# Four-layer graph neural network with edge sorting and attention sums

A Trainium2 kernel in Tile, and a series of changes to it. Each change is traced through the code, then its result is given.

The kernel ranks the edges by 128-node block, once by source and once by destination, and scatters their records by indirect DMA into the DRAM tables `R0` and `R1`, padded so that each group of 512 records belongs to one block. Each layer then loops over the groups: GpSimd gathers neighbour rows, VectorE builds a one-hot matrix, and four accumulating TensorE matmuls form the group's part of the block's sum in a PSUM tile of tag G. VectorE adds that tile into the block's row of `acc` (or of `A` in the last layer), with the block number held in a register. The last layer is a softmax over edges with a running maximum in `top`; `scores(g + 1)` is traced before `sums_of` of group g. PSUM tiles come from five tags with 2, 1, 2, 2 and 1 slots, which are the eight banks, and Tile derives all waits from the accesses to each tile.

## The inputs

The reference program's inputs, by name, type and shape:

~~~text
x: float32 [3125, 64]
src: int32 [103125]
dst: int32 [103125]
edge_attr_32: float32 [103125, 32]
edge_attr_64: float32 [103125, 64]
edge_weight: float32 [103125]
edge_weight_n2: float32 [103125]
L0_gnn_W: float32 [64, 64]
L0_gnn_b: float32 [64]
L0_gnn_deg_coeff: float32 [2]
L0_gnn_coeff_param: float32 [3]
L0_gnn_scale_param: float32 [1]
L1_gnn_We: float32 [32, 64]
L1_gnn_be: float32 [64]
L1_gnn_W1: float32 [64, 64]
L1_gnn_b1: float32 [64]
L1_gnn_W2: float32 [64, 64]
L1_gnn_b2: float32 [64]
L1_gnn_eps_gin: float32 []
L1_gnn_gamma: float32 [64]
L1_gnn_beta: float32 [64]
L2_gnn_node_ln_w: float32 [64]
L2_gnn_node_ln_b: float32 [64]
L2_gnn_node_W: float32 [32, 64]
L2_gnn_node_b: float32 [32]
L2_gnn_edge_ln_w: float32 [64]
L2_gnn_edge_ln_b: float32 [64]
L2_gnn_edge_W: float32 [32, 64]
L2_gnn_edge_b: float32 [32]
L2_gnn_red_ln_w: float32 [64]
L2_gnn_red_ln_b: float32 [64]
L2_gnn_red_W: float32 [64, 64]
L2_gnn_red_b: float32 [64]
L3_gnn_W_l: float32 [64, 384]
L3_gnn_W_r: float32 [64, 384]
L3_gnn_att: float32 [6, 64]
L3_gnn_bias: float32 [64]
~~~

## The kernel

This version passes the check below.

~~~python
import math
from contextlib import ExitStack
import concourse.bass as bass
import concourse.tile as tile
from concourse import mybir
from concourse.masks import make_identity
from concourse._compat import with_exitstack
F32 = mybir.dt.float32
I32 = mybir.dt.int32
AF = mybir.ActivationFunctionType
OP = mybir.AluOpType
AX = mybir.AxisListType
P = 128
N = 3125
D = 64
H = 6
NB = 25
NP = NB * P
E = 103125
CE = 806
EP = CE * P
TG = 4
GS = TG * P
NG0 = (EP + NB * (GS - 1)) // GS
NG1 = (EP + NP + NB * (GS - 1)) // GS
NT0, NT1 = NG0 * TG, NG1 * TG
CL = CE + NB
RW = 68
BIG = 1e30
@with_exitstack
def tile_gnn_stack(ctx: ExitStack, tc: tile.TileContext, a, out: bass.AP):
    nc = tc.nc
    V, S, G, T = nc.vector, nc.scalar, nc.gpsimd, nc.tensor
    const = ctx.enter_context(tc.tile_pool(name="const", bufs=1))
    node = ctx.enter_context(tc.tile_pool(name="node", bufs=1))
    small = ctx.enter_context(tc.tile_pool(name="small", bufs=2))
    dram = ctx.enter_context(tc.tile_pool(name="dram", bufs=1, space=bass.MemoryType.DRAM))
    psum = ctx.enter_context(tc.tile_pool(name="psum", bufs=2, space=bass.MemoryType.PSUM))
    BUFS = {"T": 2, "A": 1, "B": 2, "C": 2, "G": 1}
    def ps(tag, shape):
        return psum.tile(shape, F32, tag=tag, name="ps_" + tag, bufs=BUFS[tag])
    ident = const.tile([P, P], F32, name="ident")
    make_identity(nc, ident)
    iota1 = const.tile([P, P], F32, name="iota1")
    G.iota(iota1, pattern=[[1, P]], base=1, channel_multiplier=0, allow_small_or_imprecise_dtypes=True)
    iotap1 = const.tile([P, 1], F32, name="iotap1")
    G.iota(iotap1, pattern=[[0, 1]], base=1, channel_multiplier=1, allow_small_or_imprecise_dtypes=True)
    tri = const.tile([P, P], F32, name="tri")
    V.tensor_scalar(tri, iota1, iotap1, None, op0=OP.is_gt)
    ones = const.tile([P, P], F32, name="ones")
    V.memset(ones, 1.0)
    eps5 = const.tile([P, 1], F32, name="eps5")
    V.memset(eps5, 1e-5)
    nbig = const.tile([P, 1], F32, name="nbig")
    V.memset(nbig, -BIG)
    one1 = const.tile([P, 1], F32, name="one1")
    V.memset(one1, 1.0)
    zero1 = const.tile([P, 1], F32, name="zero1")
    V.memset(zero1, 0.0)
    def load(name, shape, src=None):
        t = const.tile(shape, F32, name="w_" + name)
        nc.sync.dma_start(t, a[name] if src is None else src)
        return t
    def over_partitions(name, n):
        ap = a[name]
        return load(name + "_b", [P, n], bass.AP(tensor=ap.tensor, offset=ap.offset, ap=[[0, P], [1, n]]))
    def column(name, n):
        return load(name + "_c", [n, 1], a[name].rearrange("(d o) -> d o", o=1))
    def affine(name_w, name_b, k, m):
        t = const.tile([k + 1, m], F32, name="aug_" + name_w)
        nc.sync.dma_start(t[0:k, :], a[name_w])
        nc.sync.dma_start(t[k:k + 1, :], a[name_b].rearrange("(o d) -> o d", o=1))
        return t
    def blocks_of(nb, per=8):
        return [(b, min(per, nb - b)) for b in range(0, nb, per)]
    def folded(name, m):
        w = load(name + "_W", [m, D])
        wt_ps = ps("A", [D, m])
        T.transpose(wt_ps, w, ident[0:m, 0:m])
        wt = const.tile([D, m], F32, name="wt_" + name)
        V.tensor_copy(wt, wt_ps)
        bcol = column(name + "_ln_b", D)
        bw = small.tile([D, P], F32, name="bw")
        V.tensor_copy(bw, bcol.to_broadcast([D, P]))
        b_ps = ps("B", [P, m])
        T.matmul(b_ps, lhsT=bw, rhs=wt, start=True, stop=True)
        bias = over_partitions(name + "_b", m)
        fb = const.tile([P, m], F32, name="fb_" + name)
        V.tensor_add(fb, b_ps, bias)
        wcol = column(name + "_ln_w", D)
        V.tensor_scalar(wt, wt, wcol, None, op0=OP.mult)
        return wt, fb
    def twice(wt, m, name):
        t = const.tile([P, 2, m], F32, name=name)
        V.memset(t, 0.0)
        V.tensor_copy(t[0:D, 0, :], wt)
        V.tensor_copy(t[D:P, 1, :], wt)
        return t
    def with_row(wt, fb, m, name):
        t = const.tile([D + 1, m], F32, name=name)
        V.tensor_copy(t[0:D, :], wt)
        V.tensor_copy(t[D:D + 1, :], fb[0:1, :])
        return t
    W0 = affine("L0_gnn_W", "L0_gnn_b", D, D)
    We = affine("L1_gnn_We", "L1_gnn_be", 32, D)
    W1 = load("L1_gnn_W1", [D, D])
    b1 = column("L1_gnn_b1", D)
    W2 = affine("L1_gnn_W2", "L1_gnn_b2", D, D)
    gamma = over_partitions("L1_gnn_gamma", D)
    beta = over_partitions("L1_gnn_beta", D)
    epsg = over_partitions("L1_gnn_eps_gin", 1)
    ewt, efb = folded("L2_gnn_edge", 32)
    ew2 = twice(ewt, 32, "ew2")
    nwt, nfb = folded("L2_gnn_node", 32)
    NW = with_row(nwt, nfb, 32, "NW")
    rwt, rfb = folded("L2_gnn_red", D)
    RWT = with_row(rwt, rfb, D, "RWT")
    rw2 = twice(rwt, D, "rw2")
    rrow = const.tile([1, TG, D], F32, name="rrow")
    for t in range(TG):
        V.tensor_copy(rrow[:, t, :], rfb[0:1, :])
    bias3 = over_partitions("L3_gnn_bias", D)
    def softplus(t, shape, pool):
        y = pool.tile(shape, F32, name="sp_y")
        u = pool.tile(shape, F32, name="sp_u")
        d = pool.tile(shape, F32, name="sp_d")
        z = pool.tile(shape, F32, name="sp_z")
        V.tensor_scalar(y, t, -1.0, None, op0=OP.mult)
        V.tensor_tensor(y, y, t, OP.min)
        S.activation(y, y, AF.Exp)
        V.tensor_scalar(u, y, 1.0, None, op0=OP.add)
        V.tensor_scalar(d, u, 1.0, None, op0=OP.subtract)
        S.activation(u, u, AF.Ln)
        V.tensor_scalar(z, d, 0.0, None, op0=OP.is_equal)
        V.tensor_add(d, d, z)
        V.tensor_add(u, u, z)
        V.reciprocal(d, d)
        V.tensor_mul(u, u, d)
        V.tensor_mul(u, u, y)
        V.scalar_tensor_tensor(t, t, 0.0, u, op0=OP.max, op1=OP.add)
    coef = over_partitions("L0_gnn_coeff_param", 3)
    cmax = small.tile([P, 1], F32, name="cmax")
    V.reduce_max(cmax, coef, AX.X)
    V.tensor_scalar(coef, coef, cmax, None, op0=OP.subtract)
    S.activation(coef, coef, AF.Exp)
    csum = small.tile([P, 1], F32, name="csum")
    V.reduce_sum(csum, coef, AX.X)
    V.reciprocal(csum, csum)
    V.tensor_scalar(coef, coef, csum, None, op0=OP.mult)
    scale0 = over_partitions("L0_gnn_scale_param", 1)
    softplus(scale0, [P, 1], small)
    degc = over_partitions("L0_gnn_deg_coeff", 2)
    Wcat = const.tile([P, H * D], F32, name="Wcat")
    nc.sync.dma_start(Wcat[0:D, :], a["L3_gnn_W_r"])
    nc.sync.dma_start(Wcat[D:P, :], a["L3_gnn_W_l"])
    WlS = const.tile([P, 3, D], F32, name="WlS")
    wl4 = a["L3_gnn_W_l"].rearrange("i (c s f) -> s i c f", c=3, s=2)
    att = const.tile([P, 3, H], F32, name="att")
    V.memset(att, 0.0)
    for s in range(2):
        nc.sync.dma_start(WlS[s * D:(s + 1) * D], wl4[s])
        for c in range(3):
            h = 2 * c + s
            nc.sync.dma_start(att[s * D:(s + 1) * D, c, h:h + 1], a["L3_gnn_att"][h].rearrange("(f o) -> f o", o=1))
    vatt = const.tile([P, H], F32, name="vatt")
    v_ps = ps("B", [P, H])
    for c in range(3):
        wt_ps = ps("T", [P, P])
        T.transpose(wt_ps, Wcat[:, c * P:(c + 1) * P], ident)
        wct = small.tile([P, P], F32, name="wct")
        V.tensor_copy(wct, wt_ps)
        T.matmul(v_ps, lhsT=wct, rhs=att[:, c, :], start=c == 0, stop=c == 2)
    V.tensor_scalar(vatt, v_ps, 0.2, None, op0=OP.mult)
    V.tensor_scalar(att, att, 0.8, None, op0=OP.mult)
    sel = const.tile([H, H, P], F32, name="sel")
    V.tensor_copy(sel, ident[0:H, 0:H][:, :, None].to_broadcast([H, H, P]))
    x = node.tile([P, NB, D], F32, name="x")
    nc.sync.dma_start(x, a["x"].rearrange("(b p) d -> p b d", p=P))
    h = node.tile([P, NB, D], F32, name="h")
    u = node.tile([P, NB, D], F32, name="u")
    wide = node.tile([P, NB, D + 1], F32, name="wide")
    acc = node.tile([P, NB, D + 1], F32, name="acc")
    xT = node.tile([D + 1, NP], F32, name="xT")
    V.memset(xT[D:D + 1, :], 1.0)
    def flat(t):
        return t.rearrange("p b d -> p (b d)")
    def normalized(dst, src, pool, nb=NB):
        st = pool.tile([P, 2, nb], F32, name="ln_st")
        sq = pool.tile([P, nb, D], F32, name="ln_sq")
        V.reduce_sum(st[:, 0, :], src, AX.X)
        V.tensor_scalar(st[:, 0, :], st[:, 0, :], 1.0 / D, None, op0=OP.mult)
        V.tensor_sub(dst, src, st[:, 0, :][:, :, None].to_broadcast([P, nb, D]))
        S.activation(sq, dst, AF.Square)
        V.reduce_sum(st[:, 1, :], sq, AX.X)
        S.activation(st[:, 1, :], st[:, 1, :], AF.Sqrt, bias=eps5, scale=1.0 / D)
        V.reciprocal(st[:, 1, :], st[:, 1, :])
        V.tensor_mul(dst, dst, st[:, 1, :][:, :, None].to_broadcast([P, nb, D]))
    def pre_norm():
        with tc.tile_pool(name="ln", bufs=1) as pool:
            normalized(h, x, pool)
        V.tensor_scalar(flat(h), flat(h), 0.0, None, op0=OP.max)
    def transposed(src):
        for b0, n in blocks_of(NB, 4):
            p = ps("T", [D, 4, P])
            for i in range(n):
                T.transpose(p[:, i, :], src[:, b0 + i, :], ident)
            S.copy(xT[0:D, b0 * P:(b0 + n) * P], p[:, 0:n, :].rearrange("d b n -> d (b n)"))
    def linear(lhs, w, m, use):
        for b0, n in blocks_of(NB):
            p = ps("A", [P, 8, m])
            for i in range(n):
                T.matmul(p[:, i, :], lhsT=lhs[:, (b0 + i) * P:(b0 + i + 1) * P], rhs=w, start=True, stop=True)
            use(p[:, 0:n, :], b0, n)
    def leaky(dst, src_ps, slope, shape):
        t = small.tile(shape, F32, name="leaky")
        S.activation(t, src_ps, AF.Copy, scale=slope)
        V.tensor_tensor(dst, src_ps, t, OP.max)
    R0 = dram.tile([NT0 * P, 4], F32, name="R0")
    R1 = dram.tile([NT1 * P, RW], F32, name="R1")
    zw = NT1 // 16 * RW
    assert NT1 % 16 == 0 and NT0 * 4 <= zw
    blk0 = const.tile([1, NG0], I32, name="blk0")
    blk1 = const.tile([1, NG1], I32, name="blk1")
    def ranked(blk, C, NG, pool, row, blk_row):
        rank = pool.tile([P, C], F32, name="rank")
        cnt = pool.tile([P, NB], F32, name="cnt")
        for k in range(NB):
            mask = pool.tile([P, C], F32, name="mask")
            pre = pool.tile([P, C], F32, name="pre")
            V.tensor_scalar(mask, blk, float(k), None, op0=OP.is_equal)
            V.tensor_tensor_scan(pre, onesc[:, 0:C], mask, 0.0, op0=OP.mult, op1=OP.add)
            V.tensor_copy(cnt[:, k:k + 1], pre[:, C - 1:C])
            if k == 0:
                V.tensor_mul(rank, mask, pre)
            else:
                V.tensor_mul(pre, mask, pre)
                V.tensor_add(rank, rank, pre)
        before = ps("A", [P, NB])
        T.matmul(before, lhsT=tri, rhs=cnt, start=True, stop=True)
        total = ps("B", [P, NB])
        T.matmul(total, lhsT=ones, rhs=cnt, start=True, stop=True)
        whole = pool.tile([P, NB], I32, name="whole")
        V.tensor_scalar(whole, total, float(GS - 1), None, op0=OP.add)
        V.tensor_scalar(whole, whole, 9, 9, op0=OP.arith_shift_right, op1=OP.logical_shift_left)
        wholef = pool.tile([P, NB], F32, name="wholef")
        V.tensor_copy(wholef, whole)
        end = pool.tile([P, NB], F32, name="end")
        V.tensor_tensor_scan(end, onesc[:, 0:NB], wholef, 0.0, op0=OP.mult, op1=OP.add)
        off = pool.tile([P, NB], F32, name="off")
        V.tensor_sub(off, end, wholef)
        V.tensor_add(off, off, before)
        V.tensor_scalar(off, off, -1.0, None, op0=OP.add)
        for k in range(NB):
            mask = pool.tile([P, C], F32, name="mask")
            V.tensor_scalar(mask, blk, float(k), off[:, k:k + 1], op0=OP.is_equal, op1=OP.mult)
            V.tensor_add(rank, rank, mask)
        pos = pool.tile([P, C], I32, name="pos")
        hi = pool.tile([P, C], I32, name="hi")
        V.tensor_copy(pos, rank)
        V.tensor_scalar(hi, pos, 7, None, op0=OP.arith_shift_right)
        V.tensor_scalar(pos, pos, P - 1, None, op0=OP.bitwise_and)
        V.scalar_tensor_tensor(row, pos, float(NG * TG), hi, op0=OP.mult, op1=OP.add)
        first = pool.tile([1, NG], F32, name="first")
        G.iota(first, pattern=[[GS, NG]], base=0, channel_multiplier=0, allow_small_or_imprecise_dtypes=True)
        bk = pool.tile([1, NG], F32, name="bk")
        V.memset(bk, 0.0)
        for k in range(NB - 1):
            V.scalar_tensor_tensor(bk, first, end[0:1, k:k + 1], bk, op0=OP.is_ge, op1=OP.add)
        V.tensor_copy(blk_row, bk)
    def scatter(dst, rows, c, rec, group):
        s = G.indirect_dma_start(out=dst, out_offset=bass.IndirectOffsetOnAxis(ap=rows[:, c:c + 1], axis=0),
                                 in_=rec, in_offset=None)
        tc.declare_no_dep(s.ins, group=group, reason="each edge has a row of its own")
        tc.add_to_no_dep_group(group, s.ins)
    def gather(dst, table, idx, c):
        G.indirect_dma_start(out=dst, out_offset=None, in_=table,
                             in_offset=bass.IndirectOffsetOnAxis(ap=idx[:, c:c + 1], axis=0))
    with tc.tile_pool(name="sort", bufs=1) as sp:
        rows0 = sp.tile([P, CE], I32, name="rows0")
        rows1 = sp.tile([P, CL], I32, name="rows1")
        rec0 = sp.tile([P, CE, 4], F32, name="rec0")
        srcf = sp.tile([P, CE], F32, name="srcf")
        dstl = sp.tile([P, CE], F32, name="dstl")
        with tc.tile_pool(name="rank", bufs=1) as rp:
            zero = rp.tile([P, zw], F32, name="zero")
            G.memset(zero, 0.0)
            nc.sync.dma_start(R0.rearrange("(p j) w -> p (j w)", p=P), zero[:, 0:NT0 * 4])
            r1 = R1.rearrange("(p j) w -> p (j w)", p=P)
            for i in range(16):
                nc.sync.dma_start(r1[:, i * zw:(i + 1) * zw], zero)
            onesc = rp.tile([P, CL], F32, name="onesc")
            V.memset(onesc, 1.0)
            srci = rp.tile([P, CE], I32, name="srci")
            dsti = rp.tile([P, CE], I32, name="dsti")
            nc.sync.dma_start(srci, a["src"].rearrange("(p c) -> p c", p=P))
            nc.sync.dma_start(dsti, a["dst"].rearrange("(p c) -> p c", p=P))
            ew = rp.tile([P, CE], F32, name="ew")
            dg = rp.tile([P, CE], F32, name="dg")
            nc.sync.dma_start(ew, a["edge_weight"].rearrange("(p c) -> p c", p=P))
            nc.sync.dma_start(dg, a["edge_weight_n2"].rearrange("(p c) -> p c", p=P))
            V.tensor_copy(srcf, srci)
            V.tensor_copy(rec0[:, :, 1], dsti)
            loc = rp.tile([P, CE], I32, name="loc")
            blk = rp.tile([P, CL], F32, name="blk")
            V.tensor_scalar(loc, srci, P - 1, None, op0=OP.bitwise_and)
            V.tensor_scalar(rec0[:, :, 0], loc, 1.0, None, op0=OP.add)
            V.tensor_scalar(loc, srci, 7, None, op0=OP.arith_shift_right)
            V.tensor_copy(blk[:, 0:CE], loc)
            V.tensor_scalar(dg, dg, degc[:, 0:1], degc[:, 1:2], op0=OP.mult, op1=OP.add)
            softplus(dg, [P, CE], rp)
            V.tensor_mul(ew, ew, dg)
            V.tensor_tensor(dg, srcf, rec0[:, :, 1], OP.not_equal)
            V.tensor_mul(rec0[:, :, 2], ew, dg)
            V.memset(rec0[:, :, 3], 0.0)
            ranked(blk[:, 0:CE], CE, NG0, rp, rows0, blk0)
            for c in range(CE):
                scatter(R0, rows0, c, rec0[:, c, :], "r0")
            blk = rp.tile([P, CL], F32, name="blk")
            V.tensor_scalar(loc, dsti, P - 1, None, op0=OP.bitwise_and)
            V.tensor_scalar(dstl, loc, 1.0, None, op0=OP.add)
            V.tensor_scalar(loc, dsti, 7, None, op0=OP.arith_shift_right)
            V.tensor_copy(blk[:, 0:CE], loc)
            G.iota(blk[:, CE:CL], pattern=[[1, NB]], base=0, channel_multiplier=0,
                   allow_small_or_imprecise_dtypes=True)
            ranked(blk, CL, NG1, rp, rows1, blk1)
        pre_norm()
        transposed(h)
        def use0(p, b0, n):
            S.copy(wide[:, b0:b0 + n, 0:D], p)
        linear(xT, W0, D, use0)
        S.activation(u, wide[:, :, 0:D], AF.Square)
        nrm = node.tile([P, NB], F32, name="nrm")
        V.reduce_sum(nrm, u, AX.X)
        S.activation(wide[:, :, D], nrm, AF.Sqrt)
        tab0 = dram.tile([NP, D + 1], F32, name="tab0")
        nc.sync.dma_start(tab0.rearrange("(b p) w -> p b w", p=P), wide)
        with tc.tile_pool(name="rec", bufs=2) as cp:
            rec = cp.tile([P, NB, RW], F32, name="rec")
            V.memset(rec, 0.0)
            G.iota(rec[:, :, 0], pattern=[[P, NB]], base=0, channel_multiplier=1,
                   allow_small_or_imprecise_dtypes=True)
            V.tensor_copy(rec[:, :, 2], iotap1.to_broadcast([P, NB]))
            for j in range(NB):
                scatter(R1, rows1, CE + j, rec[:, j, :], "r1")
            CK = 26
            ea32 = a["edge_attr_32"].rearrange("(p c) d -> p c d", p=P)
            ea64 = a["edge_attr_64"].rearrange("(p c) d -> p c d", p=P)
            for c0 in range(0, CE, CK):
                rec = cp.tile([P, CK, RW], F32, name="rec")
                ez = cp.tile([P, CK, D], F32, name="ez")
                zn = cp.tile([P, CK, D], F32, name="zn")
                nc.sync.dma_start(rec[:, :, 3:35], ea32[:, c0:c0 + CK, :])
                nc.sync.dma_start(ez, ea64[:, c0:c0 + CK, :])
                V.tensor_copy(rec[:, :, 0], srcf[:, c0:c0 + CK])
                V.tensor_copy(rec[:, :, 1], dstl[:, c0:c0 + CK])
                V.tensor_copy(rec[:, :, 2], dstl[:, c0:c0 + CK])
                V.memset(rec[:, :, 35], 1.0)
                normalized(zn, ez, cp, CK)
                znT = cp.tile([P, CK // 2, P], F32, name="znT")
                for i0 in range(0, CK // 2, 4):
                    n = min(4, CK // 2 - i0)
                    p = ps("T", [P, 4, P])
                    for i in range(n):
                        j = 2 * (i0 + i)
                        T.transpose(p[:, i, :], zn[:, j:j + 2, :].rearrange("p c d -> p (c d)"), ident)
                    S.copy(znT[:, i0:i0 + n, :], p[:, 0:n, :])
                for i0 in range(0, CK, 16):
                    n = min(16, CK - i0)
                    p = ps("A", [P, 16, 32])
                    for i in range(0, n, 2):
                        T.matmul(p[:, i:i + 2, :], lhsT=znT[:, (i0 + i) // 2, :], rhs=ew2, start=True, stop=True)
                    t = cp.tile([P, 16, 32], F32, name="het")[:, 0:n, :]
                    V.tensor_add(t, p[:, 0:n, :], efb[:, None, :].to_broadcast([P, n, 32]))
                    V.scalar_tensor_tensor(rec[:, i0:i0 + n, 36:68], t, 0.01, t, op0=OP.mult, op1=OP.max)
                for j in range(CK):
                    scatter(R1, rows1, c0 + j, rec[:, j, :], "r1")
    meta = ctx.enter_context(tc.tile_pool(name="meta", bufs=1))
    def one_hot(local, g):
        oh = work.tile([P, TG, P], F32, name="oh")
        V.tensor_tensor(oh, iota1[:, None, :].to_broadcast([P, TG, P]),
                        local[:, TG * g:TG * g + TG][:, :, None].to_broadcast([P, TG, P]), OP.is_equal)
        return oh
    def one_hot_t(oh):
        p = ps("T", [P, TG * P])
        for t in range(TG):
            T.transpose(p[:, t * P:(t + 1) * P], oh[:, t, :], ident)
        oht = work.tile([P, TG * P], F32, name="oht")
        S.copy(oht, p)
        return oht, p
    AHEAD = 4
    nosync = mybir.DependencyInfo(mybir.DependencyClass.NoSync, mybir.DependencyReason.SCHED_ONLY)
    done = []
    def block_of(row, g):
        ins, vals = nc.values_load_multi_w_load_instructions(
            row[0:1, g:g + 1], engines=[mybir.EngineType.DVE], min_val=0, max_val=NB - 1,
            skip_runtime_bounds_check_because="a count over the first NB - 1 blocks")
        if len(done) >= AHEAD:
            for i in ins:
                tc.add_manual_dep(i.ins, done[-AHEAD].ins.name, nosync, reason="few registers at once")
        return vals[0]
    def at(t, b):
        return t[:, bass.ds(b, 1)]
    def segment_sum(oh, msg, m, b):
        p = ps("G", [P, m])
        for t in range(TG):
            T.matmul(p, lhsT=oh[:, t, :], rhs=msg[:, t, :], start=t == 0, stop=t == TG - 1)
        dst = at(acc, b)[:, :, 0:m].rearrange("p a d -> p (a d)")
        done.append(V.tensor_add(dst, dst, p))
    with tc.tile_pool(name="m0", bufs=1) as mp, tc.tile_pool(name="work0", bufs=4) as work:
        r0 = mp.tile([P, NT0, 4], F32, name="r0")
        nc.sync.dma_start(r0, R0.rearrange("(p j) w -> p j w", p=P))
        other = mp.tile([P, NT0], I32, name="other")
        V.tensor_copy(other, r0[:, :, 1])
        V.memset(acc, 0.0)
        for g in range(NG0):
            wc = work.tile([P, TG, D + 1], F32, name="gath")
            for t in range(TG):
                gather(wc[:, t, :], tab0, other, TG * g + t)
            b = block_of(blk0, g)
            stage = work.tile([P, D + 1], F32, name="stage")
            V.tensor_copy(stage, at(wide, b).rearrange("p a d -> p (a d)"))
            oh = one_hot(r0[:, :, 0], g)
            oht, _ = one_hot_t(oh)
            wr = ps("A", [P, TG, D + 1])
            for t in range(TG):
                T.matmul(wr[:, t, :], lhsT=oht[:, t * P:(t + 1) * P], rhs=stage, start=True, stop=True)
            msg = work.tile([P, TG, D], F32, name="msg")
            V.tensor_mul(msg, wr[:, :, 0:D], wc[:, :, 0:D])
            q = work.tile([P, 3, TG], F32, name="q")
            V.reduce_sum(q[:, 0, :], msg, AX.X)
            V.tensor_mul(q[:, 1, :], wr[:, :, D], wc[:, :, D])
            V.tensor_scalar(q[:, 1, :], q[:, 1, :], 1e-8, None, op0=OP.max)
            V.reciprocal(q[:, 1, :], q[:, 1, :])
            V.tensor_mul(q[:, 0, :], q[:, 0, :], q[:, 1, :])
            V.tensor_scalar(q[:, 1, :], q[:, 0, :], 0.0, coef[:, 0:1], op0=OP.max, op1=OP.mult)
            V.tensor_scalar(q[:, 2, :], q[:, 0, :], 0.0, coef[:, 1:2], op0=OP.min, op1=OP.mult)
            V.tensor_add(q[:, 0, :], q[:, 1, :], q[:, 2, :])
            V.tensor_mul(q[:, 0, :], q[:, 0, :], r0[:, TG * g:TG * g + TG, 2])
            V.tensor_mul(msg, wc[:, :, 0:D], q[:, 0, :][:, :, None].to_broadcast([P, TG, D]))
            segment_sum(oh, msg, D, b)
    V.scalar_tensor_tensor(u, wide[:, :, 0:D], coef[:, 2:3], acc[:, :, 0:D], op0=OP.mult, op1=OP.add)
    V.scalar_tensor_tensor(flat(x), flat(u), scale0, flat(x), op0=OP.mult, op1=OP.add)
    srcs = meta.tile([P, NT1], I32, name="srcs")
    loc12 = meta.tile([P, NT1], F32, name="loc12")
    loc3 = meta.tile([P, NT1], F32, name="loc3")
    r1 = R1.rearrange("(p j) w -> p j w", p=P)
    def table(name, t, w):
        d = dram.tile([NP, w], F32, name=name)
        nc.sync.dma_start(d.rearrange("(b p) w -> p b w", p=P), t)
        return d
    def records(g):
        r = work.tile([P, 2 * TG, RW], F32, name="recs")
        nc.sync.dma_start(r, r1[:, TG * g:TG * (g + 2), :])
        return r
    pre_norm()
    tab1 = table("tab1", h, D)
    V.memset(acc, 0.0)
    with tc.tile_pool(name="work1", bufs=4) as work:
        for g in range(NG1):
            if g % 2 == 0:
                r = records(g)
                now = slice(TG * g, TG * (g + 2))
                V.tensor_copy(srcs[:, now], r[:, :, 0])
                V.tensor_copy(loc12[:, now], r[:, :, 1])
                V.tensor_copy(loc3[:, now], r[:, :, 2])
            j0 = TG * (g % 2)
            hs = work.tile([P, TG, D], F32, name="gath")
            for t in range(TG):
                gather(hs[:, t, :], tab1, srcs, TG * g + t)
            b = block_of(blk1, g)
            oh = one_hot(loc12, g)
            p = ps("T", [33, TG, P])
            for t in range(TG):
                T.transpose(p[:, t, :], r[:, j0 + t, 3:36], ident)
            eaT = work.tile([33, TG, P], F32, name="eaT")
            S.copy(eaT, p)
            m = ps("A", [P, TG, D])
            T.matmul(m, lhsT=ident, rhs=hs, start=True, stop=False)
            for t in range(TG):
                T.matmul(m[:, t, :], lhsT=eaT[:, t, :], rhs=We, start=False, stop=t == TG - 1)
            msg = work.tile([P, TG, D], F32, name="msg")
            S.activation(msg, m, AF.Relu)
            segment_sum(oh, msg, D, b)
    V.tensor_scalar(epsg, epsg, 1.0, None, op0=OP.add)
    V.scalar_tensor_tensor(u, h, epsg, acc[:, :, 0:D], op0=OP.mult, op1=OP.add)
    transposed(u)
    with tc.tile_pool(name="mlp", bufs=1) as mp:
        z1 = mp.tile([D + 1, NP], F32, name="z1")
        V.memset(z1[D:D + 1, :], 1.0)
        for b0, n in blocks_of(NB, 4):
            s = slice(b0 * P, (b0 + n) * P)
            p = ps("B", [D, 4 * P])
            T.matmul(p[:, 0:n * P], lhsT=W1, rhs=xT[0:D, s], start=True, stop=True)
            S.activation(z1[0:D, s], p[:, 0:n * P], AF.Relu, bias=b1)
        def use1(p, b0, n):
            leaky(u[:, b0:b0 + n, :], p, 0.2, [P, n, D])
        linear(z1, W2, D, use1)
    with tc.tile_pool(name="ln", bufs=1) as pool:
        y = pool.tile([P, NB, D], F32, name="y")
        normalized(y, u, pool)
        V.tensor_mul(y, y, gamma[:, None, :].to_broadcast([P, NB, D]))
        V.tensor_add(y, y, beta[:, None, :].to_broadcast([P, NB, D]))
        V.tensor_add(flat(x), flat(x), flat(y))
    pre_norm()
    with tc.tile_pool(name="ln", bufs=1) as pool:
        y = pool.tile([P, NB, D], F32, name="y")
        normalized(y, h, pool)
        transposed(y)
    hn = node.tile([P, NB, D], F32, name="hn")
    V.memset(hn[:, :, 32:D], 0.0)
    def use2(p, b0, n):
        leaky(hn[:, b0:b0 + n, 0:32], p, 0.01, [P, n, 32])
    linear(xT, NW, 32, use2)
    tab2 = table("tab2", hn[:, :, 0:32], 32)
    with tc.tile_pool(name="ln", bufs=1) as pool:
        y = pool.tile([P, NB, D], F32, name="y")
        normalized(y, hn, pool)
        transposed(y)
    def use2l(p, b0, n):
        leaky(u[:, b0:b0 + n, :], p, 0.01, [P, n, D])
    linear(xT, RWT, D, use2l)
    V.memset(acc, 0.0)
    with tc.tile_pool(name="work2", bufs=4) as work:
        for g in range(NG1):
            if g % 2 == 0:
                r = records(g)
            j0 = TG * (g % 2)
            m = work.tile([P, TG, D], F32, name="gath")
            for t in range(TG):
                gather(m[:, t, 0:32], tab2, srcs, TG * g + t)
            S.copy(m[:, :, 32:D], r[:, j0:j0 + TG, 36:68])
            b = block_of(blk1, g)
            oh = one_hot(loc12, g)
            mn = work.tile([P, TG, D], F32, name="mn")
            normalized(mn, m, work, TG)
            p = ps("T", [P, TG // 2, P])
            for i in range(TG // 2):
                T.transpose(p[:, i, :], mn[:, 2 * i:2 * i + 2, :].rearrange("p c d -> p (c d)"), ident)
            mT = work.tile([P, TG // 2, P], F32, name="mT")
            S.copy(mT, p)
            e = ps("A", [P, TG, D])
            T.matmul(e, lhsT=ones[0:1, :], rhs=rrow, start=True, stop=False)
            for i in range(TG // 2):
                T.matmul(e[:, 2 * i:2 * i + 2, :], lhsT=mT[:, i, :], rhs=rw2, start=False, stop=i == TG // 2 - 1)
            msg = work.tile([P, TG, D + 1], F32, name="msg1")
            V.memset(msg[:, :, D], 1.0)
            leaky(msg[:, :, 0:D], e, 0.01, [P, TG, D])
            segment_sum(oh, msg, D + 1, b)
    V.tensor_add(u, u, acc[:, :, 0:D])
    rdeg = node.tile([P, NB], F32, name="rdeg")
    V.tensor_scalar(rdeg, acc[:, :, D], 1.0, None, op0=OP.add)
    V.reciprocal(rdeg, rdeg)
    V.tensor_mul(u, u, rdeg[:, :, None].to_broadcast([P, NB, D]))
    V.tensor_add(flat(x), flat(x), flat(u))
    pre_norm()
    V.tensor_copy(wide[:, :, 0:D], h)
    V.memset(wide[:, :, D], 1.0)
    tab3 = table("tab3", wide, D + 1)
    with tc.tile_pool(name="sums", bufs=1) as sums, tc.tile_pool(name="work3", bufs=3) as work:
        A = sums.tile([P, NB, H, D + 1], F32, name="A")
        G.memset(A, 0.0)
        top = sums.tile([P, NB, H], F32, name="top")
        V.memset(top, -BIG)
        def scores(g):
            xc = work.tile([P, TG, 2 * D + 1], F32, name="xc")
            for t in range(TG):
                gather(xc[:, t, D:2 * D + 1], tab3, srcs, TG * g + t)
            b = block_of(blk1, g)
            stage = work.tile([P, D], F32, name="stage3")
            V.tensor_copy(stage, at(h, b).rearrange("p a d -> p (a d)"))
            oh = one_hot(loc3, g)
            oht, oht_ps = one_hot_t(oh)
            miss = work.tile([P, TG * P], F32, name="miss")
            S.activation(miss, oht_ps, AF.Identity, bias=nbig, scale=BIG)
            hd = ps("A", [P, TG, D])
            for t in range(TG):
                T.matmul(hd[:, t, :], lhsT=oht[:, t * P:(t + 1) * P], rhs=stage, start=True, stop=True)
            S.copy(xc[:, :, 0:D], hd)
            p = ps("T", [P, TG, P])
            for t in range(TG):
                T.transpose(p[:, t, :], xc[:, t, 0:2 * D], ident)
            xcT = work.tile([P, TG * P], F32, name="xcT")
            S.copy(xcT, p.rearrange("p t n -> p (t n)"))
            rel = work.tile([P, 3, TG * P], F32, name="rel", bufs=2)
            for c in range(3):
                s = ps("B", [P, TG * P])
                T.matmul(s, lhsT=Wcat[:, c * P:(c + 1) * P], rhs=xcT, start=True, stop=True)
                S.activation(rel[:, c, :], s, AF.Relu)
            eps_ = ps("B", [H, TG * P])
            T.matmul(eps_, lhsT=vatt, rhs=xcT, start=True, stop=False)
            for c in range(3):
                T.matmul(eps_, lhsT=att[:, c, :], rhs=rel[:, c, :], start=False, stop=c == 2)
            eT = work.tile([H, TG * P], F32, name="eT")
            V.tensor_copy(eT, eps_)
            return b, xc, oh, oht, miss, eT
        def sums_of(b, xc, oh, oht, miss, eT):
            mx = work.tile([P, 2, H], F32, name="mx")
            for k in range(H):
                eb = ps("C", [P, TG * P])
                T.matmul(eb, lhsT=sel[:, k, :], rhs=eT, start=True, stop=True)
                scr = work.tile([P, TG * P], F32, name="scr", bufs=2)
                V.tensor_tensor_reduce(scr, eb, miss, 1.0, -BIG, OP.add, OP.max, mx[:, 0, k:k + 1])
            old = at(top, b).rearrange("p a h -> p (a h)")
            V.tensor_tensor(mx[:, 0, :], mx[:, 0, :], old, OP.max)
            V.tensor_sub(mx[:, 1, :], old, mx[:, 0, :])
            V.tensor_copy(old, mx[:, 0, :])
            V.tensor_scalar(mx[:, 0, :], mx[:, 0, :], -1.0, None, op0=OP.mult)
            S.activation(mx[:, 1, :], mx[:, 1, :], AF.Exp)
            em = ps("C", [P, TG, H])
            for t in range(TG):
                T.matmul(em[:, t, :], lhsT=eT[:, t * P:(t + 1) * P], rhs=ident[0:H, 0:H], start=True, stop=False)
                T.matmul(em[:, t, :], lhsT=oht[:, t * P:(t + 1) * P], rhs=mx[:, 0, :], start=False, stop=True)
            pe = work.tile([P, TG, H], F32, name="pe")
            V.tensor_scalar(pe, em, 0.0, None, op0=OP.min)
            S.activation(pe, pe, AF.Exp)
            sm = ps("G", [P, H, D + 1])
            wm = work.tile([P, TG, H, D + 1], F32, name="wm", bufs=2)
            for t in range(TG):
                V.tensor_mul(wm[:, t], xc[:, t, D:2 * D + 1][:, None, :].to_broadcast([P, H, D + 1]),
                             pe[:, t, :][:, :, None].to_broadcast([P, H, D + 1]))
            for t in range(TG):
                T.matmul(sm, lhsT=oh[:, t, :], rhs=wm[:, t], start=t == 0, stop=t == TG - 1)
            dst = at(A, b).rearrange("p a h d -> p (a h) d")
            V.tensor_mul(dst, dst, mx[:, 1, :][:, :, None].to_broadcast([P, H, D + 1]))
            done.append(V.tensor_add(dst, dst, sm))
        ready = scores(0)
        for g in range(NG1):
            following = scores(g + 1) if g + 1 < NG1 else None
            sums_of(*ready)
            ready = following
        SC, AL = 1.0507009873554805, 1.6732632423543772
        for b0, n in blocks_of(NB):
            o = ps("A", [P, 8, D])
            for i in range(n):
                b = b0 + i
                rd = work.tile([P, H], F32, name="rd")
                V.tensor_scalar(rd, A[:, b, :, D], 1e-16, None, op0=OP.add)
                V.reciprocal(rd, rd)
                an = work.tile([P, H, D], F32, name="an")
                V.tensor_mul(an, A[:, b, :, 0:D], rd[:, :, None].to_broadcast([P, H, D]))
                p = ps("T", [P, 3, P])
                for c in range(3):
                    T.transpose(p[:, c, :], an[:, 2 * c:2 * c + 2, :].rearrange("p h d -> p (h d)"), ident)
                anT = work.tile([P, 3, P], F32, name="anT")
                S.copy(anT, p)
                for c in range(3):
                    T.matmul(o[:, i, :], lhsT=anT[:, c, :], rhs=WlS[:, c, :], start=c == 0, stop=c == 2)
            z = u[:, b0:b0 + n, :]
            y = work.tile([P, 8, D], F32, name="sel_y")[:, 0:n, :]
            V.tensor_scalar(z, o[:, 0:n, :], 1.0 / H, None, op0=OP.mult)
            V.tensor_add(z, z, bias3[:, None, :].to_broadcast([P, n, D]))
            V.tensor_scalar(y, z, 0.0, None, op0=OP.min)
            S.activation(y, y, AF.Exp)
            V.tensor_scalar(y, y, -1.0, SC * AL, op0=OP.add, op1=OP.mult)
            V.tensor_scalar(z, z, 0.0, SC, op0=OP.max, op1=OP.mult)
            V.tensor_add(z, z, y)
            V.tensor_add(z, z, x[:, b0:b0 + n, :])
            nc.sync.dma_start(out.rearrange("(b p) d -> p b d", p=P)[:, b0:b0 + n, :], z)
def kernel(**inputs):
    import numpy as np
    import concourse.bacc as bacc
    from concourse.bass_utils import run_bass_kernel_spmd
    nc = bacc.Bacc("TRN2", target_bir_lowering=False, num_devices=1)
    arrays, aps = {}, {}
    for name, v in inputs.items():
        v = np.asarray(v)
        if v.ndim == 0:
            v = v.reshape(1)
        if name in ("src", "dst"):
            v = np.concatenate([v, np.full(EP - E, NP - 1, v.dtype)])
        elif name.startswith("edge_"):
            v = np.concatenate([v, np.zeros((EP - E,) + v.shape[1:], v.dtype)])
        elif name == "x":
            v = np.concatenate([v, np.zeros((NP - N, D), v.dtype)])
        v = np.ascontiguousarray(v)
        arrays["in_" + name] = v
        aps[name] = nc.dram_tensor("in_" + name, v.shape, mybir.dt.from_np(v.dtype), kind="ExternalInput").ap()
    out = nc.dram_tensor("out_0", (NP, D), F32, kind="ExternalOutput").ap()
    with tile.TileContext(nc) as tc:
        tile_gnn_stack(tc, aps, out)
    r = run_bass_kernel_spmd(nc, [arrays], core_ids=[0])
    return r.results[0]["out_0"][:N]
~~~

## The check

Each version is built for the chip and then run in the instruction-level simulator with its race detector on. The run must end, and the outputs must be finite and agree with the reference within bounds. A version can fail by a data race (a PSUM bank conflict among them), a semaphore race, a deadlock, NaN or inf, wrong values, a read of memory that it has not written, or a refusal by the build. The simulator fills memory that was never written with NaN and refuses most reads of bytes that still belong to an earlier tile. Tile gives a tile its slot at its first write; tiles of one tag take their slots in the order in which the code first writes them, while other ready work may be reordered; a deadlock over slots is found when the kernel is built.

## Change 1, to the kernel above

~~~diff
--- before.py
+++ after.py
@@ -561,7 +561,7 @@
         G.memset(A, 0.0)
         top = sums.tile([P, NB, H], F32, name="top")
         V.memset(top, -BIG)
-        def scores(g):
+        for g in range(NG1):
             xc = work.tile([P, TG, 2 * D + 1], F32, name="xc")
             for t in range(TG):
                 gather(xc[:, t, D:2 * D + 1], tab3, srcs, TG * g + t)
@@ -592,11 +592,9 @@
                 T.matmul(eps_, lhsT=att[:, c, :], rhs=rel[:, c, :], start=False, stop=c == 2)
             eT = work.tile([H, TG * P], F32, name="eT")
             V.tensor_copy(eT, eps_)
-            return b, xc, oh, oht, miss, eT
-        def sums_of(b, xc, oh, oht, miss, eT):
             mx = work.tile([P, 2, H], F32, name="mx")
             for k in range(H):
-                eb = ps("C", [P, TG * P])
+                eb = ps("B", [P, TG * P])
                 T.matmul(eb, lhsT=sel[:, k, :], rhs=eT, start=True, stop=True)
                 scr = work.tile([P, TG * P], F32, name="scr", bufs=2)
                 V.tensor_tensor_reduce(scr, eb, miss, 1.0, -BIG, OP.add, OP.max, mx[:, 0, k:k + 1])
@@ -606,7 +604,7 @@
             V.tensor_copy(old, mx[:, 0, :])
             V.tensor_scalar(mx[:, 0, :], mx[:, 0, :], -1.0, None, op0=OP.mult)
             S.activation(mx[:, 1, :], mx[:, 1, :], AF.Exp)
-            em = ps("C", [P, TG, H])
+            em = ps("A", [P, TG, H])
             for t in range(TG):
                 T.matmul(em[:, t, :], lhsT=eT[:, t * P:(t + 1) * P], rhs=ident[0:H, 0:H], start=True, stop=False)
                 T.matmul(em[:, t, :], lhsT=oht[:, t * P:(t + 1) * P], rhs=mx[:, 0, :], start=False, stop=True)
@@ -623,11 +621,6 @@
             dst = at(A, b).rearrange("p a h d -> p (a h) d")
             V.tensor_mul(dst, dst, mx[:, 1, :][:, :, None].to_broadcast([P, H, D + 1]))
             done.append(V.tensor_add(dst, dst, sm))
-        ready = scores(0)
-        for g in range(NG1):
-            following = scores(g + 1) if g + 1 < NG1 else None
-            sums_of(*ready)
-            ready = following
         SC, AL = 1.0507009873554805, 1.6732632423543772
         for b0, n in blocks_of(NB):
             o = ps("A", [P, 8, D])
~~~

The change merges `scores` and `sums_of` into one loop body per group, dropping the one-group lookahead, and moves `eb` from tag C to tag B and `em` from tag C to tag A. Two things are to be checked: whether `hd` releases the single slot of tag A without waiting on `em`, and whether every `s`, `eps_` and `eb` tile is released without waiting on a later tile of tag B.

Tag A has one slot, first written by `hd`, then `em`, then the next group's `hd`. Four matmuls write `hd` from `oht` and `stage`, and its reader is `S.copy(xc[:, :, 0:D], hd)`. None of these uses `em`, so the copy runs and the slot passes to `em`. That tile is freed by `V.tensor_scalar(pe, em, 0.0, None, op0=OP.min)`, so for its slot the next `hd` waits only on a tile of the group before it.

Tag B has two slots and ten tiles per group: three `s`, one `eps_`, six `eb`. Each `s` ends with its own Relu into `rel[:, c, :]`. `eps_` uses `vatt`, `att`, `xcT` and the three `rel` slices, and ends with `V.tensor_copy(eT, eps_)`. Each `eb` uses `sel` and `eT`, and ends with its own `V.tensor_tensor_reduce`, whose other input `miss` was made earlier from `oht_ps`. Every wait therefore points backwards.

T, A, B and G take 2 + 1 + 2 + 1 = 6 banks. Each group updates `top` and `A` before the next group's updates, so the running maximum keeps its order.

Verdict: it passes the check.

Result: the version passed the check.

## Change 2, on top of change 1

~~~diff
--- before.py
+++ after.py
@@ -36,9 +36,8 @@
     small = ctx.enter_context(tc.tile_pool(name="small", bufs=2))
     dram = ctx.enter_context(tc.tile_pool(name="dram", bufs=1, space=bass.MemoryType.DRAM))
     psum = ctx.enter_context(tc.tile_pool(name="psum", bufs=2, space=bass.MemoryType.PSUM))
-    BUFS = {"T": 2, "A": 1, "B": 2, "C": 2, "G": 1}
     def ps(tag, shape):
-        return psum.tile(shape, F32, tag=tag, name="ps_" + tag, bufs=BUFS[tag])
+        return psum.tile(shape, F32, tag=tag, name="ps_" + tag)
     ident = const.tile([P, P], F32, name="ident")
     make_identity(nc, ident)
     iota1 = const.tile([P, P], F32, name="iota1")
~~~

The change removes the `BUFS` table, so that every tag requested through `ps` takes the `psum` pool's default of two buffers. Two things are to be checked: whether all tags still requested through `ps`, at two slots each, fit together in the eight PSUM banks, and whether the read-modify-write additions into `acc` and `A` stay ordered when two tiles of tag G are live.

In the version it starts from, `ps` is asked for T, A, B and G: `eb` uses B and `em` uses A. The largest tiles of T, A and B, such as `[P, 4, P]`, `[P, 8, D]` and `[P, TG * P]`, hold 512 fp32 values, which is 2 KiB. The largest of G, `[P, H, D + 1]`, holds 390 values, 1,560 bytes. Each slot is one bank, and four tags at two slots are 8 banks, exactly what PSUM has.

A tile of G is read by `done.append(V.tensor_add(dst, dst, p))`, where `dst` is a slice of `acc`, or by `done.append(V.tensor_add(dst, dst, sm))`, where it is a slice of `A`. Within a layer each add reads and writes the same tile, `acc` or `A`, as the add before it, and in the last layer so does `V.tensor_mul` before each add. Tile orders these accesses by that tile, whichever G slot supplies the other input.

The second slot lets TensorE fill one bank while VectorE reads another; each add still follows the four matmuls of its own tile. The sums keep group order.

Verdict: it passes the check.

Result: the version passed the check.

## Change 3, on top of change 2

~~~diff
--- before.py
+++ after.py
@@ -603,7 +603,7 @@
             V.tensor_copy(old, mx[:, 0, :])
             V.tensor_scalar(mx[:, 0, :], mx[:, 0, :], -1.0, None, op0=OP.mult)
             S.activation(mx[:, 1, :], mx[:, 1, :], AF.Exp)
-            em = ps("A", [P, TG, H])
+            em = ps("C", [P, TG, H])
             for t in range(TG):
                 T.matmul(em[:, t, :], lhsT=eT[:, t * P:(t + 1) * P], rhs=ident[0:H, 0:H], start=True, stop=False)
                 T.matmul(em[:, t, :], lhsT=oht[:, t * P:(t + 1) * P], rhs=mx[:, 0, :], start=False, stop=True)
~~~

The change moves `em`, the tile of shifted scores in the last layer's group loop, from PSUM tag A to tag C. Two things are to be checked: whether the slots of all tags then requested from `psum` fit within the eight banks, and whether each `start=True` matmul into `em` comes only after the previous slice's accumulation in that bank has ended.

In the version it starts from, `ps` takes the pool default of `bufs=2` for every tag, and the tags in use are T, A, B and G, which is 8 banks. `em` now asks for C. Tag A does not disappear with it: `hd`, the tiles of `linear` and the final `o` still request it. `em` is small, `[P, TG, H]` or 24 fp32 values per partition, but a PSUM tile is padded to one bank. Five tags at two slots need 10 banks, 20,480 bytes per partition. The Trainium skill's page "PSUM — Partial Sum Buffer" gives 8 banks of 2 KiB, 16,384 bytes. The pool `psum` does not fit.

In `em`, each slice gets a `start=True, stop=False` matmul and directly after it a `start=False, stop=True` matmul. Tile keeps the matmuls into one bank of a tile in the order of the code, and the same page states that matmuls complete in program order, so each slice is finished before the next one starts. The accumulation is sound, but the pool's space is claimed while the kernel is built, so the build stops there and no matmul runs.

Verdict: the build refuses it.

Result: the version was refused by the build.

~~~text
ValueError: Not enough space for pool "psum" with 20 kb per partition, max_allocated=0 in MemoryType.PSUM. There was 8 banks left
  Pool allocated at kernel.py:38
  line 672, in kernel: tile_gnn_stack(tc, aps, out)
~~~

## Change 4, on top of change 2

~~~diff
--- before.py
+++ after.py
@@ -591,9 +591,11 @@
                 T.matmul(eps_, lhsT=att[:, c, :], rhs=rel[:, c, :], start=False, stop=c == 2)
             eT = work.tile([H, TG * P], F32, name="eT")
             V.tensor_copy(eT, eps_)
+            return b, xc, oh, oht, miss, eT
+        def sums_of(b, xc, oh, oht, miss, eT):
             mx = work.tile([P, 2, H], F32, name="mx")
             for k in range(H):
-                eb = ps("B", [P, TG * P])
+                eb = ps("C", [P, TG * P])
                 T.matmul(eb, lhsT=sel[:, k, :], rhs=eT, start=True, stop=True)
                 scr = work.tile([P, TG * P], F32, name="scr", bufs=2)
                 V.tensor_tensor_reduce(scr, eb, miss, 1.0, -BIG, OP.add, OP.max, mx[:, 0, k:k + 1])
~~~

The change inserts `return b, xc, oh, oht, miss, eT` and a `def sums_of(...)` header between the copy into `eT` and the allocation of `mx`, and moves `eb` from tag B to tag C. Two things are to be checked: whether every group's sums and the final DMAs to `out` are still issued, and whether the tags requested from `psum` at two slots each fit in eight banks.

In the version it starts from, the group body stands directly under `for g in range(NG1):` inside `tile_gnn_stack`. The inserted `return b, xc, oh, oht, miss, eT` has the indentation of that body, so it returns from `tile_gnn_stack` itself. At g = 0 the trace reaches `V.tensor_copy(eT, eps_)` and leaves. The header `def sums_of(b, xc, oh, oht, miss, eT):` is never executed, and neither is the last loop over `blocks_of(NB)`, which holds the store into `out`, `nc.sync.dma_start(out.rearrange("(b p) d -> p b d", p=P)[:, b0:b0 + n, :], z)`. No group's sums of the last layer and no output DMA are issued.

The executed requests use T, A, B and G, which at two slots are 8 banks. `eb = ps("C", [P, TG * P])` would add a fifth tag and make 10, a second fault, but it lies in the body of `sums_of` and is not reached.

The build therefore goes through. `kernel` ignores the returned tuple, runs the program and reads `out_0`, whose 3,125 × 64 returned elements were never written and hold the simulator's NaN.

Verdict: it produces NaN or inf.

Result: the version produced NaN or inf.

~~~text
output 0 (3125, 64): relative error nan (under 2e-2 is asked for); farthest at (0, 0): nan for -3.866455316543579; 200000 of 200000 elements are not finite
~~~

## Change 5, to the kernel above

~~~diff
--- before.py
+++ after.py
@@ -606,7 +606,7 @@
             V.tensor_copy(old, mx[:, 0, :])
             V.tensor_scalar(mx[:, 0, :], mx[:, 0, :], -1.0, None, op0=OP.mult)
             S.activation(mx[:, 1, :], mx[:, 1, :], AF.Exp)
-            em = ps("C", [P, TG, H])
+            em = ps("A", [P, TG, H])
             for t in range(TG):
                 T.matmul(em[:, t, :], lhsT=eT[:, t * P:(t + 1) * P], rhs=ident[0:H, 0:H], start=True, stop=False)
                 T.matmul(em[:, t, :], lhsT=oht[:, t * P:(t + 1) * P], rhs=mx[:, 0, :], start=False, stop=True)
~~~

The change moves `em` in `sums_of` from PSUM tag C to tag A, which has one buffer and also holds `hd` of `scores`. Two things are to be checked: whether `hd` of the following group can be written and released without waiting on `em` of the current group, and whether each slice's two-matmul accumulation in `em` ends before the next `start=True` in that bank.

Tag A's single slot is first written in the order `hd` of group 0, `hd` of group 1, `em` of group 0, `hd` of group 2, `em` of group 1. `hd` of group g + 1 is computed from `oht` and `stage` of that group and read by `S.copy(xc[:, :, 0:D], hd)`. Its `oht` and `xc` come from `work3` with three buffers, so they reuse slots of group g - 2, whose `sums_of` stands earlier. Nothing on this path needs `em` of group g. That `em` takes the slot after the copy and is freed by `V.tensor_scalar(pe, em, 0.0, None, op0=OP.min)`, and for the slot only the next tile of the tag waits on it, which is `hd` of group g + 2 as long as there is one. The waits form a chain without a circle.

Each slice `em[:, t, :]` gets its `start=True, stop=False` matmul and directly after it the `start=False, stop=True` one. The Trainium skill's page "PSUM — Partial Sum Buffer" states that matmuls complete in program order and that opening a group clears the bank's written-bits, not its data. Tile keeps the matmuls into one bank of a tile in the order of the code, so no matmul into `em` moves ahead of another. Slice t is complete when slice t + 1 opens, so its values stay. The tags still take 2 + 1 + 2 + 2 + 1 = 8 banks.

Verdict: it passes the check.

Result: the version passed the check.
